# A change to a kernel

A Trainium2 kernel in raw Bass. Each change is traced through the code before it is run; then its result is given, and at the end why.

## The inputs

From the reference program:

~~~python
kernel_name = 'mk_decoder_postln_d1_seqx_r4_c12c78'
~~~

The reference program's inputs, by name, type and shape:

~~~text
x: float32 [16, 112, 256]
ctx_768: float32 [16, 375, 192]
L0_attn_Wq: float32 [256, 256]
L0_attn_Wk: float32 [256, 256]
L0_attn_Wv: float32 [256, 256]
L0_attn_Wfc: float32 [256, 256]
L0_attn_bfc: float32 [256]
L0_attn_gamma: float32 [256]
L0_attn_beta: float32 [256]
L0_xattn_Wq: float32 [256, 256]
L0_xattn_bq: float32 [256]
L0_xattn_Wk: float32 [192, 256]
L0_xattn_bk: float32 [256]
L0_xattn_Wv: float32 [192, 256]
L0_xattn_bv: float32 [256]
L0_xattn_Wo: float32 [256, 256]
L0_xattn_bo: float32 [256]
L0_ffn_w_gate: float32 [704, 256]
L0_ffn_w_up: float32 [704, 256]
L0_ffn_w_down: float32 [256, 704]
~~~

## The kernel

This version passes the check below. Parts that the changes do not touch are left out, as marked.

~~~python
from contextlib import ExitStack
import concourse.bass as bass
from concourse import mybir
F32 = mybir.dt.float32
BF16 = mybir.dt.bfloat16
U32 = mybir.dt.uint32
I32 = mybir.dt.int32
ALU = mybir.AluOpType
ACT = mybir.ActivationFunctionType
X = mybir.AxisListType.X
B, N, D = 16, 112, 256
NK, DC = 375, 192
H, HD = 16, 16
FF, BLK = 704, 16
KC, KP = 3, 125
DK = D // 128
CK = DC // 2
WP, WJ = 88, 8
FT = [(c * 128, min(128, FF - c * 128)) for c in range((FF + 127) // 128)]
TERMS = [(0, 3), (1, 2), (2, 1)]
ROWS = 16 * sum(n for _, n in TERMS)
SHIFT = 3
CLAMP = 10000.0
# ... lines 24 to 29 stand in the diff
FFN_LOOPED = B - 6
def exists(it, s):
    return not isinstance(it, int) or 0 <= s < B
def seq(it, s):
# ... lines 34 to 36 left out
class Steps:
    def __init__(self, base=0):
        self.base, self.n = base, 0
    def next(self):
        self.n += 1
        return self.base + self.n
def decoder_layer(nc, x, ctx_in, Wq, Wk, Wv, Wfc, bfc, gamma, beta, xWq, xbq, xWk, xbk, xWv, xbv, xWo, xbo,
                  w_gate, w_up, w_down, out):
    ctx = ExitStack()
    with ctx:
# ... lines 47 to 49 left out
        def sem(name, credit=0):
            made = ctx.enter_context(nc.semaphore(name))
            if credit:
                credited.append((made, credit))
            return made
        def two(name, credit=0):
            return [sem(f"{name}{p}", credit) for p in range(2)]
        ident = sb("ident", [128, 128])
# ... lines 58 to 60 left out
        heads = sb("heads", [N, B, D])
# ... lines 62 to 64 left out
        xwq, xwo = (sb(n, [128, DK, D]) for n in ("xwq", "xwo"))
        xwk, xwv = (sb(n, [CK, 2, D]) for n in ("xwk", "xwv"))
        bfc_b, gamma_b, beta_b, bo_b = (sb(n, [N, D]) for n in ("bfc_b", "gamma_b", "beta_b", "bo_b"))
        bv_b = sb("bv_b", [KP, D])
        bqT, bkT, bvT = (sb(n, [128, DK]) for n in ("bqT", "bkT", "bvT"))
        wgT, wuT = sb("wgT", [128, DK, FF]), sb("wuT", [128, DK, FF])
        wdT = sb("wdT", [128, len(FT), D])
        causal = sb("causal", [N, N])
        mhalf = sb("mhalf", [128, 1])
        clampc = sb("clampc", [N, 1])
        arena = sb("arena", [128, 12288])
        place = [0]
        def carve(words):
# ... lines 78 to 87 stand in the diff
        prob = [carve(KC * 4 * N).rearrange("p (c n) -> p c n", c=KC) for _ in range(4)]
        place[0] = 0
        hat = [carve(FF) for _ in range(2)]
        hq = [carve(FF) for _ in range(2)]
        fh = [[carve(FF) for _ in range(2)] for _ in range(2)]
        fx = [[carve(D) for _ in range(2)] for _ in range(2)]
        hqT = [carve(len(FT) * N).rearrange("p (c n) -> p c n", n=N) for _ in range(2)]
        att = [carve(D) for _ in range(2)]
        attT = [carve(DK * N).rearrange("p (k n) -> p k n", n=N) for _ in range(2)]
        xq = [carve(D) for _ in range(2)]
        xqT = [carve(DK * N).rearrange("p (k n) -> p k n", n=N) for _ in range(2)]
        yo = [carve(D) for _ in range(2)]
        place[0] = 0
        xs, hs, vs, x1s = ([carve(D)[0:N] for _ in range(4)] for _ in range(4))
        xsT, hT = ([carve(DK * N).rearrange("p (k n) -> p k n", n=N) for _ in range(4)] for _ in range(2))
        qkT = [carve(2 * DK * N).rearrange("p (k n) -> p k n", n=N) for _ in range(4)]
# ... lines 104 to 109 stand in the diff
        rstd = [sb(f"rstd{p}", [N, 2]) for p in range(2)]
        mvy, rstdy = ([sb(f"{n}{p}", [N, 2]) for p in range(2)] for n in ("mvy", "rstdy"))
        cx = [sb(f"cx{p}", [KP, KC, DC]) for p in range(2)]
        cxsum = [sb(f"cxsum{p}", [CK, 2]) for p in range(2)]
        cxT = [sb(f"cxT{p}", [CK, 2, NK]) for p in range(2)]
        parts_flat = [sb(f"parts{p}", [128, 3 * DK * (NK + N)], BF16) for p in range(2)]
        parts = [t[:].rearrange("p (t m k) -> p t m k", t=3, m=DK) for t in parts_flat]
        by_head = [t[:, 0:2 * DK * D].bitcast(F32) for t in parts_flat]
# ... lines 118 to 127 left out
        scale = [sb(f"scale{p}", [128, 2 * 128]) for p in range(2)]
# ... lines 129 to 132 left out
        k_dram = nc.dram_tensor("k_parts", [2, 3, 2, HD, H // 2, NK], BF16).ap()
        q_dram = nc.dram_tensor("q_parts", [2, 3, 2, HD, H // 2, N], BF16).ap()
        floor_dram = nc.dram_tensor("floor_rows", [2, H * N], F32).ap()
        ps = ctx.enter_context(nc.psum_tensor("ps", [128, 8 * 512], F32))
        bank = [ps[:, i * 512:(i + 1) * 512] for i in range(8)]
        self_w, cross_w, ffn_w = sem("self_w"), sem("cross_w"), sem("ffn_w")
        consts = sem("consts")
# ... lines 140 to 146 stand in the diff
        qk_ps, qk_ok, v_ps, v_ok, bfc_ok = sem("qk_ps"), sem("qk_ok"), sem("v_ps"), sem("v_ok"), sem("bfc_ok")
        s_ps, s_masked, s_max, p_ok, pT_ps, pT_ok = (sem(n) for n in ("s_ps", "s_masked", "s_max", "p_ok", "pT_ps", "pT_ok"))
        pv_ps, h_sum, hvar_ok, hroot_ok = (sem(n) for n in ("pv_ps", "h_sum", "hvar_ok", "hroot_ok"))
        h_ok, hT_ps, hT_ok, fc_ps = sem("h_ok"), sem("hT_ps"), sem("hT_ok"), sem("fc_ps")
        x1_sum, x1var_ok, x1root_ok = (sem(n) for n in ("x1_sum", "x1var_ok", "x1root_ok"))
        x1_ok, x1T_ps, x1T_ok = sem("x1_ok"), sem("x1T_ps"), sem("x1T_ok")
        c_in, cT_ps, cT_ok = two("c_in"), sem("cT_ps"), sem("cT_ok")
        k_ps, k_hi, k_rest = sem("k_ps"), sem("k_hi"), sem("k_rest")
        vx_ps, vx_ok, q_ps, q_hi, q_rest = sem("vx_ps"), sem("vx_ok"), sem("q_ps"), sem("q_hi"), sem("q_rest")
        vm_ps, vm_ok = sem("vm_ps"), sem("vm_ok")
        split_ok = sem("split_ok")
        to_dram = [two("to_dram_low"), two("to_dram_high")]
        stacked = [two("stacked_low"), two("stacked_high")]
        sx_ps, sx_max = sem("sx_ps"), sem("sx_max", 3)
        neg_ok, mparts_ok, floor_ok = sem("neg_ok"), sem("mparts_ok"), sem("floor_ok")
        mT_ps, mT_ok = sem("mT_ps"), sem("mT_ok")
        mrow_in, floor_out, floor_in = two("mrow_in", 16), two("floor_out", 16), two("floor_in")
        st_ps, exp_ok, clip_ok = sem("st_ps"), sem("exp_ok", 2), sem("clip_ok")
        prob_free = sem("prob_free", 4)
        oT_ok, o_ps, heads_ok = sem("oT_ok", 1), sem("o_ps"), sem("heads_ok")
        nan_cnt, nan_ps, nan_ok = sem("nan_cnt"), sem("nan_ps"), sem("nan_ok")
        bo_ok = sem("bo_ok")
        att_ok, aT_ps, aT_cp, aT_ok = sem("att_ok"), sem("aT_ps"), sem("aT_cp"), sem("aT_ok")
        wo_ps, x2_sum, x2_ok = sem("wo_ps"), sem("x2_sum"), sem("x2_ok")
        xgrid_ok, xq_ok, xqT_ps, xqT_ok = sem("xgrid_ok"), sem("xq_ok"), sem("xqT_ps"), sem("xqT_ok")
        gate_ps, up_ps, silu_ok, hidden_ok = sem("gate_ps"), sem("up_ps"), sem("silu_ok"), sem("hidden_ok")
        hgrid_ok, hq_ok, hqT_ps, hqT_ok = sem("hgrid_ok"), sem("hq_ok"), sem("hqT_ps"), sem("hqT_ok")
        dn_ps, y_sum, y_ok = sem("dn_ps"), sem("y_sum"), sem("y_ok")
        y_out = two("y_out", 16)
        xvar_ok, xroot_ok, yvar_ok, yroot_ok = sem("xvar_ok"), sem("xroot_ok"), sem("yvar_ok"), sem("yroot_ok")
        block = ctx.enter_context(nc.Block())
        @block.sync
        def _(sp):
            def rows_of(w):
                return w.rearrange("(k p) n -> p k n", p=128)
            sp.dma_start(wq[:], rows_of(Wq)).then_inc(self_w, 16)
            sp.dma_start(wk[:], rows_of(Wk)).then_inc(self_w, 16)
            sp.dma_start(wv[:], rows_of(Wv)).then_inc(self_w, 16)
            sp.dma_start(wfc[:], rows_of(Wfc)).then_inc(self_w, 16)
# ... lines 186 to 194 stand in the diff
            sp.dma_start(xwv[:], xWv.rearrange("(k p) n -> p k n", p=CK)).then_inc(cross_w, 16)
            sp.dma_start(bo_b[:], xbo.partition_broadcast(N)).then_inc(cross_w, 16)
            sp.dma_start(bv_b[:], xbv.partition_broadcast(KP)).then_inc(cross_w, 16)
            for k in range(DK):
                sp.dma_start(bqT[:, k:k + 1], xbq[k * 128:(k + 1) * 128].rearrange("(h d) -> d h", d=HD), allow_slow_non_contiguous=True).then_inc(cross_w, 16)
# ... lines 200 to 208 stand in the diff
                    sp.wait_ge(x1_sum, b - 3)
                    sp.sem_inc(waits_met, 1)
                    sp.dma_start(xs[q], x[b]).then_inc(x_in[q], 16)
            def context(b, u, p):
                sp.dma_start(cx[p][:], ctx_in[b].rearrange("(p c) d -> p c d", c=KC)).then_inc(c_in[p], 16)
            def parts_out(b, u, p, half, first=False):
                sp.wait_ge(split_ok, 4 * b + 3 + half)
                sp.sem_inc(waits_met, 1)
                if not first:
                    sp.wait_ge(stacked[half][p], 16 * 6 * u)
                    sp.sem_inc(waits_met, 1)
                for to, of in ((k_dram, parts[p][:, :, half, 0:NK]), (q_dram, parts[p][:, :, half, NK:NK + N])):
                    sp.dma_start(to[p, :, half].rearrange("t d h k -> (d h) t k"), of).then_inc(to_dram[half][p], 16)
            def stacks_in(b, u, p, half, first=False):
                sp.wait_ge(to_dram[half][p], 32 * (u + 1))
                sp.sem_inc(waits_met, 1)
                if not first:
                    sp.wait_ge(exp_ok, GROUPS * (b - 2) + GROUPS // 2 * (half + 1) + 2)
                    sp.sem_inc(waits_met, 1)
                lo, hi, row = half * H // 2, (half + 1) * H // 2, 0
                for part, times in TERMS:
                    keys_of = k_dram[p, part, half].rearrange("d h k -> d (h k)").unsqueeze(0).broadcast_to([times, HD, H // 2 * NK])
# ... lines 231 to 234 left out
            def rows_in(b, u, p):
                sp.wait_ge(mT_ok, b + 1)
                sp.sem_inc(waits_met, 1)
# ... lines 238 to 240 left out
            def floor_rows(b, u, p, first=False):
                sp.wait_ge(floor_out[p], 16 * (u + 1) + 16)
                sp.sem_inc(waits_met, 1)
                if not first:
                    sp.wait_ge(clip_ok, 4 * b)
                    sp.sem_inc(waits_met, 1)
                sp.dma_start(floor_b[:], floor_dram[p].partition_broadcast(KP)).then_inc(floor_in[p], 16)
            def cross_step(it, s):
# ... lines 249 to 253 left out
                if not static or s + 4 < B:
                    sp.wait_ge(cT_ps, 2 * (it * 2 + s + 3))
                    sp.sem_inc(waits_met, 1)
# ... lines 257 to 285 left out
            with sp.Fori(0, B // 2) as it:
                for p in range(2):
                    b = it * 2 + p
                    sp.wait_ge(y_ok, b + 1)
                    sp.sem_inc(waits_met, 1)
# ... lines 291 to 293 left out
            sp.sem_inc(waits_met, 1)
        @block.tensor
        def _(pe):
            def mm(o, l, r, start=True, stop=True):
                return nc.tensor.matmul(o, l, r, start=start, stop=stop)
# ... lines 299 to 324 stand in the diff
                if exists(it, s + 3):
                    b, u, q = a
                    pe.wait_ge(x_in[q], 16 * (u + 1))
                    if not isinstance(it, int) or s > 0:
                        pe.wait_ge(x1T_ok, b - 3)
                    for k in range(DK):
                        last = turn(bank[0][:, k * N:(k + 1) * N], xs[q][:, k * 128:(k + 1) * 128], ident[0:N, 0:N])
                    last.then_inc(xT_ps, 1)
                if exists(it, s + 2):
                    b, u, q = c
                    pe.wait_ge(qk_ok, b + 1)
                    if not isinstance(it, int) or b > 0:
# ... lines 337 to 340 left out
                if exists(it, s + 1):
# ... lines 342 to 344 left out
                    if not isinstance(it, int) or b > 0:
                        pe.wait_ge(h_sum, b)
                    mm(bank[5][0:N, 0:D], prT[q], vs[q]).then_inc(pv_ps, 1)
                if exists(it, s):
                    b, u, q = e
                    pe.wait_ge(hT_ok, b + 1)
                    if not isinstance(it, int) or b > 0:
# ... lines 352 to 366 left out
                if exists(it, s + 2):
                    b, u, q = c
                    pe.wait_ge(p_ok, b + 1)
                    turn(bank[4][0:N, 0:N], pr[q], ident[0:N, 0:N]).then_inc(pT_ps, 1)
# ... lines 371 to 399 left out
            pe.wait_ge(cross_w, 16 * 11)
            pe.wait_ge(scaled, 9)
# ... lines 402 to 450 left out
            def turn_maxima(b, u, p, first=False):
# ... lines 452 to 455 left out
                pe.sem_inc(waits_met, 1)
                turn(bank[7][0:3 * H, 0:N // 2].bitcast(BF16), mparts[p][:].rearrange("q t h -> q (t h)"), identb[0:N, 0:N])
                turn(bank[7][0:H, 256:256 + N], floor[p][:], ident[0:N, 0:N]).then_inc(mT_ps, 1)
            def heads_of(b, u, p, i):
                pe.wait_ge(clip_ok, 4 * b + i + 1)
                if i == 0:
                    pe.wait_ge(oT_ok, b + 1)
                    pe.wait_ge(vm_ok, min(b + 3, B) if isinstance(b, int) else b + 3)
# ... lines 464 to 553 left out
            for s in range(3):
# ... lines 555 to 570 left out
                if s:
                    pe.wait_ge(vm_ok, s)
                mean_value(1, None, s)
                if s == 0:
# ... lines 575 to 580 stand in the diff
            for h in range(3):
                scores(*seq(0, 1), h)
            cross_step(0, 0)
            with pe.Fori(0, LOOPED // 2) as it:
# ... lines 585 to 594 left out
            def turn_att(b, u, p, first=False):
# ... lines 596 to 598 left out
                for k in range(DK):
                    last = turn(bank[0][:, k * N:(k + 1) * N], att[p][0:N, k * 128:(k + 1) * 128], ident[0:N, 0:N])
# ... lines 601 to 626 left out
            def down(b, u, p, first=False):
# ... lines 628 to 630 left out
                for c, (o, m) in enumerate(FT):
                    last = mm(bank[1][0:N, D:2 * D], hqT[p][0:m, c, :], wdT[0:m, c, :], start=(c == 0), stop=(c == len(FT) - 1))
                last.then_inc(dn_ps, 1)
            def ffn_step(it, s):
# ... lines 635 to 638 left out
                if exists(it, s - 1):
                    down(*seq(it, s - 1), first=isinstance(it, int) and s == 1)
# ... lines 641 to 649 left out
                    ffn_step(it, s)
            for s in range(FFN_LOOPED + 2, B + 1):
                ffn_step(0, s)
        @block.scalar
# ... lines 654 to 670 stand in the diff
                    act.wait_ge(xT_ps, b + 1)
                    copy(xsT[q], bank[0][:, 0:DK * N].rearrange("p (k n) -> p k n", n=N)).then_inc(xT_ok, 1)
                if exists(it, s + 2):
                    b, u, q = seq4(it, s + 2)
# ... lines 675 to 677 left out
                    copy(prT[q], bank[4][0:N, 0:N]).then_inc(pT_ok, 1)
                if exists(it, s + 3):
                    b, u, q = seq4(it, s + 3)
                    act.wait_ge(v_ps, b + 1)
                    copy(vs[q], bank[2][0:N, 0:D]).then_inc(v_ok, 1)
                if exists(it, s + 1):
                    b, u, q = seq4(it, s + 1)
                    act.wait_ge(hT_ps, b + 1)
                    copy(hT[q], bank[6][:, 0:DK * N].rearrange("p (k n) -> p k n", n=N)).then_inc(hT_ok, 1)
                if exists(it, s):
                    b, u, q = seq4(it, s)
                    act.wait_ge(x1T_ps, b + 1)
                    copy(x1T[:, :, bass.ds(b * N, N)], bank[0][:, DK * N:2 * DK * N].rearrange("p (k n) -> p k n", n=N)).then_inc(x1T_ok, 1)
# ... lines 691 to 697 left out
            act.wait_ge(cross_w, 16 * 11)
            act.wait_ge(scaled, 9)
            def context_turned(b, u, p, k):
                act.wait_ge(cT_ps, 2 * b + k + 1)
                nc.scalar.activation(cxT[p][:, k, :], bank[3][0:CK, 0:NK], ACT.Identity, accum_out=cxsum[p][:, k:k + 1]).then_inc(cT_ok, 1)
            def queries_high(b, u, p, first=False):
                act.wait_ge(q_ps, b + 1)
                act.wait_ge(vx_ok, 1 if first else 2 * b - 1)
                for m in range(DK):
                    nc.scalar.activation(parts[p][:, 0, m, NK:NK + N], bank[3][:, D + m * N:D + (m + 1) * N], ACT.Identity,
                                         bias=bqT[:, m:m + 1]).then_inc(q_hi, 1)
# ... lines 709 to 722 left out
            def rows_of_maxima(b, u, p):
# ... lines 724 to 727 left out
                copy(floorT[p][:], bank[7][0:H, 256:256 + N]).then_inc(mT_ok, 1)
            def weights(b, u, p, g):
# ... lines 730 to 733 left out
                nc.scalar.activation(prob[i][0:KP, c, :], bank[4 + g % 2][0:KP, 0:4 * N], ACT.Exp,
                                     accum_out=wsum[:, bass.ds(b * GROUPS + g, 1)]).then_inc(exp_ok, 1)
            def heads_sum(b, u, p):
                act.wait_ge(prob_free, 4 * (b + 1) + 4)
                copy(oT[p][:], bank[6][:, 0:4 * N].rearrange("p (i n) -> p i n", n=N)).then_inc(oT_ok, 1)
# ... lines 739 to 771 left out
            for s in range(3):
                context_turned(*seq(0, s), 0)
                context_turned(*seq(0, s), 1)
                if s < 2:
                    keys_high(*seq(0, s), 0, first=True)
# ... lines 777 to 782 stand in the diff
            with act.Fori(0, LOOPED // 2) as it:
                for s in range(1, 3):
                    cross_step(it, s)
            for s in range(LOOPED + 1, B):
# ... lines 787 to 790 left out
            def ffn_step(it, s):
                if exists(it, s - 1):
                    b, u, p = seq(it, s - 1)
                    act.wait_ge(hqT_ps, b + 1)
                    copy(hqT[p][:, 0:4, :], bank[6][:, 0:4 * N].rearrange("p (c n) -> p c n", n=N))
                    copy(hqT[p][:, 4, :], bank[7][:, 0:N])
                    copy(hqT[p][0:64, 5, :], bank[7][0:64, N:2 * N]).then_inc(hqT_ok, 1)
                if exists(it, s + 2):
                    b, u, p = seq(it, s + 2)
                    act.wait_ge(aT_ps, b + 1)
                    copy(attT[p], bank[0][:, 0:DK * N].rearrange("p (k n) -> p k n", n=N)).then_inc(aT_cp, 1)
                if exists(it, s + 3):
                    b, u, p = seq(it, s + 3)
                    copy(att[p][0:N], heads[:, bass.ds(b, 1), :].rearrange("q b d -> q (b d)")).then_inc(att_ok, 1)
                if exists(it, s + 1):
                    b, u, p = seq(it, s + 1)
                    act.wait_ge(xqT_ps, b + 1)
                    copy(xqT[p], bank[1][:, 0:DK * N].rearrange("p (k n) -> p k n", n=N)).then_inc(xqT_ok, 1)
                    act.wait_ge(gate_ps, b + 1)
                    for u in range(2):
                        last = nc.scalar.activation(hat[p][0:N, u * FF // 2:(u + 1) * FF // 2], bank[2 + u][0:N, 0:FF // 2], ACT.Silu)
# ... lines 812 to 815 left out
                for s in range(2, 4):
                    ffn_step(it, s)
            for s in range(FFN_LOOPED + 2, B + 1):
                ffn_step(0, s)
# ... lines 820 to 887 stand in the diff
                    b, u, q = seq4(it, s)
# ... lines 889 to 908 stand in the diff
                    nc.vector.tensor_scalar(x1[:, b, :], x1s[q], mv_x[q][:, 0:1], rstd_x[q][:, 1:2], ALU.subtract, ALU.mult).then_inc(dve_step, 1)
                    dve.wait_ge(dve_step, steps.next())
# ... lines 911 to 916 stand in the diff
                steps = Steps(it * SS + base)
                for s in range(1, 5):
                    self_step(it, s)
            assert steps.n == SS, steps.n
# ... lines 921 to 928 left out
            def values(b, u, p, chunks, first=False, queries_of=None):
# ... lines 930 to 935 left out
                for n, c in enumerate(chunks):
                    last = nc.vector.tensor_tensor(vx[p][:, c, :, 0:HD], bank[3][0:KP, n * D:(n + 1) * D].rearrange("p (h d) -> p h d", d=HD),
                                                   bv_b[:].rearrange("p (h d) -> p h d", d=HD), ALU.add)
                last.then_inc(vx_ok, 1)
            def queries_rest(b, u, p):
                dve.wait_ge(q_hi, DK * (b + 1))
                for m in range(DK):
                    last = nc.vector.scalar_tensor_tensor(out=rest[p][:, m, NK:NK + N], in0=bank[3][:, D + m * N:D + (m + 1) * N], scalar=bqT[:, m:m + 1],
                                                          in1=parts[p][:, 0, m, NK:NK + N], op0=ALU.add, op1=ALU.subtract)
                last.then_inc(q_rest, 1)
            def keys_rest(b, u, p, m, first=False):
# ... lines 947 to 949 left out
                nc.vector.scalar_tensor_tensor(out=rest[p][:, m, 0:NK], in0=bank[3][:, 0:NK], scalar=bkT[:, m:m + 1],
                                               in1=parts[p][:, 0, m, 0:NK], op0=ALU.add, op1=ALU.subtract).then_inc(k_rest, 1)
            def maxima(b, u, p, *hs):
                for h in hs:
                    dve.wait_ge(sx_ps, H * b + h + 1)
                    nc.vector.tensor_reduce(nmx[p][:, H + h:H + h + 1], bank[h % 3][0:N, 0:NK], X, ALU.max, negate=True).then_inc(sx_max, 1)
            def shifts(b, u, p):
# ... lines 957 to 960 left out
                dve.wait_ge(dve_step, steps.next())
                nc.vector.tensor_tensor(nmx[p][:, H:2 * H], nmx[p][:, 0:H], mparts[p][:, 0, :], ALU.subtract).then_inc(dve_step, 1)
                dve.wait_ge(dve_step, steps.next())
                nc.vector.tensor_copy(mparts[p][:, 1, :], nmx[p][:, H:2 * H]).then_inc(dve_step, 1)
                dve.wait_ge(dve_step, steps.next())
                nc.vector.tensor_tensor(mparts[p][:, 2, :], nmx[p][:, H:2 * H], mparts[p][:, 1, :], ALU.subtract).then_inc(mparts_ok, 1)
# ... lines 967 to 972 left out
            def heads_out(b, u, p):
                dve.wait_ge(o_ps, b + 1)
                o4 = bank[7][0:N, :].rearrange("q (h e) -> q h e", e=32)
                nc.vector.reciprocal(rden[p][:], o4[:, :, HD]).then_inc(dve_step, 1)
                dve.wait_ge(dve_step, steps.next())
                nc.vector.tensor_tensor(heads[:, bass.ds(b, 1), :].rearrange("q b (h d) -> q (b h) d", d=HD), o4[:, :, 0:HD],
                                        rden[p][:].unsqueeze(2).broadcast_to([N, H, HD]), ALU.mult).then_inc(heads_ok, 1)
# ... lines 980 to 1044 left out
            nc.vector.tensor_reduce(flag[:, B * GROUPS:B * GROUPS + 1], bank[0][:, 0:B * GROUPS], X, ALU.max).then_inc(dve_step, 1)
            dve.wait_ge(dve_step, steps.next())
# ... lines 1047 to 1052 left out
            def ffn_step(it, s):
                if exists(it, s + 1):
                    b, u, p = seq(it, s + 1)
                    nb = D // BLK
                    grid(steps, N, of_row(b), scale[p][0:N, 0:nb], scale[p][0:N, nb:2 * nb], fx[p][0][0:N], fx[p][1][0:N]).then_inc(xgrid_ok, 1)
                if exists(it, s + 2):
                    b, u, p = seq(it, s + 2)
                    nc.vector.tensor_copy(vmean[p][:, :, :], vmeanT[:, :, bass.ds(b, 1)]).then_inc(dve_step, 1)
                    dve.wait_ge(dve_step, steps.next())
                    dve.wait_ge(aT_cp, b + 1)
                    dve.sem_inc(waits_met, 1)
# ... lines 1064 to 1067 left out
                if exists(it, s):
                    b, u, p = seq(it, s)
                    nb = FF // BLK
                    lo = 2 * D // BLK
                    grid(steps, N, hat[p][0:N], scale[p][0:N, lo:lo + nb], scale[p][0:N, lo + nb:lo + 2 * nb], fh[p][0][0:N], fh[p][1][0:N]).then_inc(hgrid_ok, 1)
                if exists(it, s + 2):
                    b, u, p = seq(it, s + 2)
                    dve.wait_ge(wo_ps, b + 1)
                    nc.vector.tensor_tensor(of_row(b), bank[0][0:N, DK * N:DK * N + D], of_row(b), ALU.add).then_inc(x2_sum, 1)
                    dve.wait_ge(x2_sum, b + 1)
                    dve.sem_inc(waits_met, 1)
                    centre(steps, st6[p], mv[p], of_row(b)).then_inc(xvar_ok, 1)
                if exists(it, s - 1):
# ... lines 1081 to 1085 left out
                    nc.vector.tensor_tensor(yo[p][0:N], bank[1][0:N, D:2 * D], of_row(b), ALU.add).then_inc(y_sum, 1)
                    dve.wait_ge(y_sum, b + 1)
                    centre(steps, st6[p], mvy[p], yo[p][0:N]).then_inc(yvar_ok, 1)
                if exists(it, s + 2):
                    b, u, p = seq(it, s + 2)
                    dve.wait_ge(xroot_ok, b + 1)
                    nc.vector.tensor_scalar(of_row(b), of_row(b), mv[p][:, 0:1], rstd[p][:, 1:2], ALU.subtract, ALU.mult).then_inc(x2_ok, 1)
# ... lines 1093 to 1100 left out
                if exists(it, s - 1):
                    b, u, p = seq(it, s - 1)
                    dve.wait_ge(yroot_ok, b + 1)
                    nc.vector.tensor_scalar(yo[p][0:N], yo[p][0:N], mvy[p][:, 0:1], rstdy[p][:, 1:2], ALU.subtract, ALU.mult).then_inc(y_ok, 1)
                if exists(it, s + 2):
                    dve.wait_ge(x2_ok, it * 2 + s + 3)
                if exists(it, s + 1):
                    dve.wait_ge(hidden_ok, it * 2 + s + 2)
                    dve.sem_inc(waits_met, 1)
# ... lines 1110 to 1122 left out
        def _(pool):
            for free, credit in credited:
                pool.sem_inc(free, credit)
            steps = Steps()
            for t in (ident, identb, causal):
                nc.gpsimd.memset(t[:], 0.0).then_inc(pool_step, 1)
                pool.wait_ge(pool_step, steps.next())
            for t in (ident, identb):
                nc.gpsimd.affine_select(out=t[:], in_=t[:], compare_op=ALU.not_equal, fill=1.0, base=0, pattern=[[-1, 128]], channel_multiplier=1).then_inc(pool_step, 1)
                pool.wait_ge(pool_step, steps.next())
            nc.gpsimd.affine_select(out=causal[:], in_=causal[:], compare_op=ALU.is_ge, fill=-3e38, base=0, pattern=[[-1, N]], channel_multiplier=1).then_inc(pool_step, 1)
            pool.wait_ge(pool_step, steps.next())
            nc.gpsimd.memset(mhalf[:], -0.5).then_inc(pool_step, 1)
            pool.wait_ge(pool_step, steps.next())
            nc.gpsimd.memset(clampc[:], -CLAMP).then_inc(pool_step, 1)
            pool.wait_ge(pool_step, steps.next())
            nc.gpsimd.memset(ones[:], 1.0).then_inc(pool_step, 1)
            pool.wait_ge(pool_step, steps.next())
            for p in range(2):
                nc.gpsimd.memset(vx[p][:], 0.0).then_inc(pool_step, 1)
                pool.wait_ge(pool_step, steps.next())
                nc.gpsimd.memset(vx[p][:, :, :, HD:HD + 1], 1.0).then_inc(pool_step, 1)
                pool.wait_ge(pool_step, steps.next())
            nc.gpsimd.memset(flag[:, B * GROUPS:], 0.0).then_inc(consts, 1)
            base = steps.n
            def root(steps, mean_var, to):
                pool.sem_inc(waits_met, 1)
                nc.gpsimd.tensor_scalar(to[:, 0:1], mean_var[:, 1:2], EPS, None, ALU.add).then_inc(pool_step, 1)
                pool.wait_ge(pool_step, steps.next())
                return nc.gpsimd.tensor_tensor(to[:, 1:2], to[:, 0:1], mhalf[0:N, :], ALU.pow)
            pool.wait_ge(self_w, 16 * 7)
            def self_step(it, s):
# ... lines 1155 to 1162 left out
                if exists(it, s + 3):
                    b, u, q = seq4(it, s + 3)
                    pool.wait_ge(xT_ps, b + 1)
                    pool.sem_inc(waits_met, 1)
                    nc.gpsimd.tensor_tensor(xs[q], xs[q], bfc_b[:], ALU.add).then_inc(bfc_ok, 1)
# ... lines 1168 to 1179 left out
            def split(b, u, p, first=False):
                if not first:
                    for half in range(2):
                        pool.wait_ge(to_dram[half][p], 32 * u)
                        pool.sem_inc(waits_met, 1)
                for lo, hi, m in ((0, NK, 0), (NK, NK + N, 0), (NK, NK + N, 1), (0, NK, 1)):
# ... lines 1186 to 1189 left out
                    pool.sem_inc(waits_met, 1)
                    nc.gpsimd.tensor_copy(parts[p][:, 1, m, lo:hi], rest[p][:, m, lo:hi]).then_inc(pool_step, 1)
                    pool.wait_ge(pool_step, steps.next())
                    nc.gpsimd.tensor_tensor(parts[p][:, 2, m, lo:hi], rest[p][:, m, lo:hi], parts[p][:, 1, m, lo:hi], ALU.subtract).then_inc(split_ok, 1)
# ... lines 1194 to 1196 left out
            pool.wait_ge(cross_w, 16 * 11)
            nc.gpsimd.tensor_tensor(x1[:], x1[:], bo_b[:].unsqueeze(1).broadcast_to([N, B, D]), ALU.add).then_inc(bo_ok, 1)
# ... lines 1199 to 1205 left out
            def rescale(grid_ok, b, values, scales, to):
                pool.wait_ge(grid_ok, b + 1)
                pool.sem_inc(waits_met, 1)
                blocks = lambda a: a.rearrange("p (b e) -> p b e", e=BLK)
                nb = values.free_size() // BLK
# ... lines 1211 to 1261 left out
~~~

## The check

Each version is built for the chip and then run in the instruction-level simulator with its race detector on. The run must end, and the outputs must be finite and agree with the reference within bounds. A version can fail by a data race, a semaphore race, a deadlock, NaN or inf, wrong values, a read of memory that it has not written, or a refusal by the build. The simulator fills memory that was never written with NaN and refuses most reads of bytes that still belong to an earlier tile.

## Change 1, to the kernel above

~~~diff
--- before.py
+++ after.py
@@ -24,6 +24,8 @@
 EPS = 1e-5
 GROUPS = 4 * KC
 ROUNDER = 1.5 * 2.0 ** 22
+W_STEPS, W_CHUNKS = 10, B
+FREE = (0, 1, 2, 4, 5, 7)
 TWO_ONES = 1.0 + 0x3F80 * 2.0 ** -23
 LOOPED = B - 6
 SELF_LOOPED = B - 4
@@ -78,10 +80,6 @@
             place[0] += words
             assert place[0] <= 12288
             return arena[:, place[0] - words:place[0]]
-        raw_g = carve(WJ * D).rearrange("p (j k) -> p j k", k=D)
-        raw_u = carve(WJ * D).rearrange("p (j k) -> p j k", k=D)
-        raw_d = carve(2 * FF).rearrange("p (j k) -> p j k", k=FF)
-        tmp = [carve(WJ * D) for _ in range(3)]
         place[0] = 0
         kst_words = [carve(H * NK // 2) for _ in range(2)]
         kst = [w.bitcast(BF16).rearrange("p (h k) -> p h k", k=NK) for w in kst_words]
@@ -104,6 +102,10 @@
         sc, pr, prT = ([carve(N)[0:N] for _ in range(4)] for _ in range(3))
         row, st_h, st_x = ([carve(6)[0:N] for _ in range(4)] for _ in range(3))
         mv_h, rstd_h, mv_x, rstd_x = ([carve(2)[0:N] for _ in range(4)] for _ in range(4))
+        raw_gu = heads[0:WP].rearrange("p b d -> p (b d)")
+        raw_d_words = carve(2 * FF)
+        raw_d = raw_d_words.rearrange("p (j k) -> p j k", k=FF)
+        tmp = [carve(FF) for _ in range(2)]
         rest = [sb(f"rest{p}", [128, DK, NK + N]) for p in range(2)]
         st6 = [sb(f"st6{p}", [N, 6]) for p in range(2)]
         mv = [sb(f"mv{p}", [N, 2]) for p in range(2)]
@@ -140,7 +142,7 @@
         waits_met = sem("waits_met")
         dve_step = sem("dve_step")
         pool_step = sem("pool_step")
-        w_quant, w_turned, w_kept = sem("w_quant"), sem("w_turned"), sem("w_kept")
+        w_step, w_turned, w_kept = sem("w_step"), sem("w_turned"), sem("w_kept")
         scaled = sem("scaled")
         stacks_one = sem("stacks_one")
         x_in, xT_ps, xT_ok = [sem(f"x_in{i}") for i in range(4)], sem("xT_ps"), sem("xT_ok")
@@ -186,9 +188,8 @@
             sp.dma_start(bfc_b[:], bfc.partition_broadcast(N)).then_inc(self_w, 16)
             sp.dma_start(gamma_b[:], gamma.partition_broadcast(N)).then_inc(self_w, 16)
             sp.dma_start(beta_b[:], beta.partition_broadcast(N)).then_inc(self_w, 16)
-            sp.dma_start(raw_g[0:WP], w_gate.rearrange("(j p) k -> p j k", p=WP)).then_inc(ffn_w, 16)
-            sp.dma_start(raw_u[0:WP], w_up.rearrange("(j p) k -> p j k", p=WP)).then_inc(ffn_w, 16)
-            sp.dma_start(raw_d, w_down.rearrange("(j p) k -> p j k", p=128)).then_inc(ffn_w, 16)
+            for b in range(4):
+                sp.dma_start(xs[b], x[b]).then_inc(x_in[b], 16)
             sp.dma_start(by_head[0].rearrange("p (k n) -> p k n", k=DK), rows_of(xWq)).then_inc(cross_w, 16)
             sp.dma_start(xwo[:], rows_of(xWo)).then_inc(cross_w, 16)
             sp.dma_start(by_head[1][0:CK].rearrange("p (k n) -> p k n", k=2), xWk.rearrange("(k p) n -> p k n", p=CK)).then_inc(cross_w, 16)
@@ -200,9 +201,9 @@
             sp.dma_start(bvT[:], xbv.rearrange("(k p) -> p k", p=128), allow_slow_non_contiguous=True).then_inc(cross_w, 16)
             for k in range(DK):
                 sp.dma_start(bkT[:, k:k + 1], xbk[k * 128:(k + 1) * 128].rearrange("(h d) -> d h", d=HD), allow_slow_non_contiguous=True).then_inc(cross_w, 16)
-            sp.wait_ge(w_kept, 14)
-            for b in range(4):
-                sp.dma_start(xs[b], x[b]).then_inc(x_in[b], 16)
+            for w, of in enumerate((w_gate, w_up)):
+                sp.dma_start(raw_gu[:, w * WJ * D:(w + 1) * WJ * D].rearrange("p (j k) -> p j k", k=D), of.rearrange("(j p) k -> p j k", p=WP)).then_inc(ffn_w, 16)
+            sp.dma_start(raw_d, w_down.rearrange("(j p) k -> p j k", p=128)).then_inc(ffn_w, 16)
             with sp.Fori(0, B // 4 - 1) as it:
                 for s in range(4, 8):
                     b, u, q = seq4(it, s)
@@ -299,26 +300,6 @@
             def turn(o, i, idt):
                 return nc.tensor.transpose(o, i, idt)
             pe.wait_ge(consts, 1)
-            n = 0
-            for w, raw in enumerate((raw_g, raw_u)):
-                pe.wait_ge(w_quant, w + 1)
-                for k in range(DK):
-                    for jh in range(2):
-                        if n >= 8:
-                            pe.wait_ge(w_kept, n - 7)
-                        for j in range(4):
-                            last = turn(bank[n % 8][:, j * WP:(j + 1) * WP], raw[0:WP, jh * 4 + j, k * 128:(k + 1) * 128], ident[0:WP, 0:WP])
-                        last.then_inc(w_turned, 1)
-                        n += 1
-            pe.wait_ge(w_quant, 3)
-            for c, (o, m) in enumerate(FT):
-                if n >= 8:
-                    pe.wait_ge(w_kept, n - 7)
-                for j in range(2):
-                    last = turn(bank[n % 8][0:m, j * 128:(j + 1) * 128], raw_d[:, j, o:o + m], ident[:, :])
-                last.then_inc(w_turned, 1)
-                n += 1
-            pe.wait_ge(w_kept, 14)
             pe.wait_ge(self_w, 16 * 7)
             def self_step(it, s):
                 a, c, d, e = (seq4(it, s + n) for n in (3, 2, 1, 0))
@@ -575,6 +556,25 @@
                     keys_gone(s, 1)
                     values(*seq(0, 0), (0, 1))
                     pe.wait_ge(vx_ok, 2)
+            pe.wait_ge(w_step, W_STEPS * W_CHUNKS)
+            n = 0
+            for w in range(2):
+                raw = raw_gu[:, w * WJ * D:(w + 1) * WJ * D].rearrange("p (j k) -> p j k", k=D)
+                for k in range(DK):
+                    for jh in range(2):
+                        if n >= 6:
+                            pe.wait_ge(w_kept, n - 5)
+                        for j in range(4):
+                            last = turn(bank[FREE[n % 6]][:, j * WP:(j + 1) * WP], raw[:, jh * 4 + j, k * 128:(k + 1) * 128], ident[0:WP, 0:WP])
+                        last.then_inc(w_turned, 1)
+                        n += 1
+            for c, (o, m) in enumerate(FT):
+                pe.wait_ge(w_kept, n - 5)
+                for j in range(2):
+                    last = turn(bank[FREE[n % 6]][0:m, j * 128:(j + 1) * 128], raw_d[:, j, o:o + m], ident[:, :])
+                last.then_inc(w_turned, 1)
+                n += 1
+            pe.wait_ge(w_kept, 14)
             for h in range(H):
                 scores(*seq(0, 0), h)
             turn_maxima(*seq(0, 0), first=True)
@@ -654,17 +654,6 @@
         def _(act):
             def copy(o, i):
                 return nc.scalar.copy(o, i)
-            n = 0
-            for w, WT in enumerate((wgT, wuT)):
-                for k in range(DK):
-                    for jh in range(2):
-                        act.wait_ge(w_turned, n + 1)
-                        copy(WT[:, k, jh * 352:(jh + 1) * 352], bank[n % 8][:, 0:352]).then_inc(w_kept, 1)
-                        n += 1
-            for c, (o, m) in enumerate(FT):
-                act.wait_ge(w_turned, n + 1)
-                copy(wdT[0:m, c, :], bank[n % 8][0:m, 0:D]).then_inc(w_kept, 1)
-                n += 1
             def self_step(it, s):
                 if exists(it, s + 3):
                     b, u, q = seq4(it, s + 3)
@@ -777,6 +766,17 @@
                     queries_high(*seq(0, s), first=True)
                     keys_high(*seq(0, s), 1, first=True)
                     mean_value(*seq(0, s))
+            n = 0
+            for w, WT in enumerate((wgT, wuT)):
+                for k in range(DK):
+                    for jh in range(2):
+                        act.wait_ge(w_turned, n + 1)
+                        copy(WT[:, k, jh * 352:(jh + 1) * 352], bank[FREE[n % 6]][:, 0:352]).then_inc(w_kept, 1)
+                        n += 1
+            for c, (o, m) in enumerate(FT):
+                act.wait_ge(w_turned, n + 1)
+                copy(wdT[0:m, c, :], bank[FREE[n % 6]][0:m, 0:D]).then_inc(w_kept, 1)
+                n += 1
             floor_of(*seq(0, 0))
             rows_of_maxima(*seq(0, 0))
             cross_step(0, 0)
@@ -820,68 +820,97 @@
         @block.vector
         def _(dve):
             def grid(steps, P, src, sc_, rs, t0, t1):
-                nb = src.free_size() // BLK
-                blocks = lambda a: a.rearrange("p (b e) -> p b e", e=BLK)
-                v = nc.vector
-                v.tensor_reduce(sc_, blocks(src), X, ALU.max, apply_absolute_value=True).then_inc(dve_step, 1)
+                scale_of(P, src, sc_).then_inc(dve_step, 1)
                 dve.wait_ge(dve_step, steps.next())
-                v.tensor_scalar(sc_, sc_, 1.0 / 6.0, 1e-12, ALU.mult, ALU.max).then_inc(dve_step, 1)
+                guard(sc_).then_inc(dve_step, 1)
                 dve.wait_ge(dve_step, steps.next())
-                v.reciprocal(rs, sc_).then_inc(dve_step, 1)
+                nc.vector.reciprocal(rs, sc_).then_inc(dve_step, 1)
                 dve.wait_ge(dve_step, steps.next())
-                v.tensor_scalar(rs, rs, 1.0 - 2.0 ** -22, None, ALU.mult).then_inc(dve_step, 1)
+                nudge(rs).then_inc(dve_step, 1)
                 dve.wait_ge(dve_step, steps.next())
-                v.tensor_tensor(blocks(t0), blocks(src), rs.unsqueeze(2).broadcast_to([P, nb, BLK]), ALU.mult).then_inc(dve_step, 1)
+                by_block(P, t0, src, rs).then_inc(dve_step, 1)
                 dve.wait_ge(dve_step, steps.next())
-                v.tensor_scalar(t1.bitcast(U32), t0.bitcast(U32), 0x7F800000, None, ALU.bitwise_and).then_inc(dve_step, 1)
+                power(t1, t0).then_inc(dve_step, 1)
                 dve.wait_ge(dve_step, steps.next())
-                v.tensor_scalar(t1, t1, 1.0, ROUNDER, ALU.max, ALU.mult).then_inc(dve_step, 1)
+                rounder(t1).then_inc(dve_step, 1)
                 dve.wait_ge(dve_step, steps.next())
-                v.tensor_tensor(t0, t0, t1, ALU.add).then_inc(dve_step, 1)
+                nc.vector.tensor_tensor(t0, t0, t1, ALU.add).then_inc(dve_step, 1)
                 dve.wait_ge(dve_step, steps.next())
-                return v.tensor_tensor(t0, t0, t1, ALU.subtract)
+                return nc.vector.tensor_tensor(t0, t0, t1, ALU.subtract)
+            def scale_of(P, src, sc_):
+                return nc.vector.tensor_reduce(sc_, src.rearrange("p (b e) -> p b e", e=BLK), X, ALU.max, apply_absolute_value=True)
+            def guard(sc_):
+                return nc.vector.tensor_scalar(sc_, sc_, 1.0 / 6.0, 1e-12, ALU.mult, ALU.max)
+            def nudge(rs):
+                return nc.vector.tensor_scalar(rs, rs, 1.0 - 2.0 ** -22, None, ALU.mult)
+            def by_block(P, to, src, factors):
+                return nc.vector.tensor_tensor(to.rearrange("p (b e) -> p b e", e=BLK), src.rearrange("p (b e) -> p b e", e=BLK),
+                                               factors.unsqueeze(2).broadcast_to([P, factors.free_size(), BLK]), ALU.mult)
+            def power(to, a):
+                return nc.vector.tensor_scalar(to.bitcast(U32), a.bitcast(U32), 0x7F800000, None, ALU.bitwise_and)
+            def rounder(e):
+                return nc.vector.tensor_scalar(e, e, 1.0, ROUNDER, ALU.max, ALU.mult)
             steps = Steps()
-            dve.wait_ge(ffn_w, 48)
-            for n, (raw, P, L) in enumerate(((raw_g, WP, WJ * D), (raw_u, WP, WJ * D), (raw_d, 128, 2 * FF))):
-                flat = raw[0:P].rearrange("p j k -> p (j k)")
-                s = scale[0][0:P, 0:L // BLK]
-                r = scale[1][0:P, 0:L // BLK]
-                grid(steps, P, flat, s, r, tmp[0][0:P, 0:L], tmp[1][0:P, 0:L]).then_inc(dve_step, 1)
-                dve.wait_ge(dve_step, steps.next())
-                nc.vector.tensor_tensor(flat.rearrange("p (b e) -> p b e", e=BLK), tmp[0][0:P, 0:L].rearrange("p (b e) -> p b e", e=BLK),
-                                        s.unsqueeze(2).broadcast_to([P, L // BLK, BLK]), ALU.mult).then_inc(w_quant, 1)
-                dve.wait_ge(w_quant, n + 1)
-            dve.wait_ge(cross_w, 16 * 11)
             dve.wait_ge(consts, 1)
-            for w, P, factor, raw in ((xwq, 128, HD ** -0.5, by_head[0]), (xwk, CK, 1.0, by_head[1])):
-                for km in range(2 * DK):
-                    columns = slice(km * 128, (km + 1) * 128)
-                    nc.vector.tensor_scalar(w[:].rearrange("p k n -> p (k n)")[:, columns].rearrange("p (d h) -> p h d", d=HD),
-                                            raw[0:P, columns].rearrange("p (h d) -> p h d", d=HD), factor, None, ALU.mult).then_inc(scaled, 1)
-            nc.vector.tensor_scalar(bqT[:], bqT[:], HD ** -0.5, None, ALU.mult).then_inc(scaled, 1)
             def centre(steps, stats, mean_var, y):
                 nc.vector.bn_stats(stats[:], y).then_inc(dve_step, 1)
                 dve.wait_ge(dve_step, steps.next())
                 dve.sem_inc(waits_met, 1)
                 return nc.vector.bn_aggr(mean_var[:], stats[:])
             dve.wait_ge(self_w, 16 * 7)
+            def chunk(it, s):
+                if not isinstance(it, int):
+                    return raw_gu[:, bass.ds((it * 4 + s + 3) * D, D)], WP, it * 4 + s + 1
+                if s in (-1, 0):
+                    return raw_gu[:, (s + 1) * 2 * D:(s + 2) * 2 * D], WP, s + 1
+                if s in (B - 3, B - 2):
+                    return raw_d_words[:, (s - B + 3) * FF:(s - B + 4) * FF], 128, s + 1
+                return None
             def self_step(it, s):
+                part = chunk(it, s)
+                if part:
+                    w, P, c = part
+                    done = c * W_STEPS
+                    words = w.free_size()
+                    nb = words // BLK
+                    sc_, rs, t0, t1 = scale[0][0:P, 0:nb], scale[0][0:P, nb:2 * nb], tmp[0][0:P, 0:words], tmp[1][0:P, 0:words]
+                    if s == -1:
+                        dve.wait_ge(ffn_w, 48)
+                    else:
+                        dve.wait_ge(w_step, done)
+                    dve.sem_inc(waits_met, 1)
+                    scale_of(P, w, sc_).then_inc(w_step, 1)
                 if exists(it, s + 2):
                     b, u, q = seq4(it, s + 2)
                     dve.wait_ge(s_ps, b + 1)
                     nc.vector.scalar_tensor_tensor(out=sc[q], in0=bank[3][0:N, 0:N], scalar=D ** -0.5, in1=causal[:],
                                                    op0=ALU.mult, op1=ALU.add).then_inc(s_masked, 1)
+                if part:
+                    dve.wait_ge(w_step, done + 1)
+                    guard(sc_).then_inc(w_step, 1)
+                if exists(it, s + 2):
                     dve.wait_ge(s_masked, b + 1)
                     nc.vector.tensor_reduce(row[q][:, 0:1], sc[q], X, ALU.max, negate=True).then_inc(s_max, 1)
+                if part:
+                    dve.wait_ge(w_step, done + 2)
+                    nc.vector.reciprocal(rs, sc_).then_inc(w_step, 1)
                 if exists(it, s + 1):
                     b, u, q = seq4(it, s + 1)
                     dve.wait_ge(p_ok, b + 1)
                     nc.vector.reciprocal(row[q][:, 2:3], row[q][:, 1:2]).then_inc(dve_step, 1)
+                if part:
+                    dve.wait_ge(w_step, done + 3)
+                    nudge(rs).then_inc(w_step, 1)
+                if exists(it, s + 1):
                     dve.wait_ge(dve_step, steps.next())
                     dve.wait_ge(pv_ps, b + 1)
                     dve.wait_ge(v_ok, b + 1)
                     nc.vector.scalar_tensor_tensor(out=hs[q], in0=bank[5][0:N, 0:D], scalar=row[q][:, 2:3], in1=vs[q],
                                                    op0=ALU.mult, op1=ALU.add).then_inc(h_sum, 1)
+                if part:
+                    dve.wait_ge(w_step, done + 4)
+                    by_block(P, t0, w, rs).then_inc(w_step, 1)
+                if exists(it, s + 1):
                     dve.wait_ge(h_sum, b + 1)
                     centre(steps, st_h[q], mv_h[q], hs[q]).then_inc(hvar_ok, 1)
                 if exists(it, s):
@@ -889,20 +918,38 @@
                     dve.wait_ge(fc_ps, b + 1)
                     dve.wait_ge(bfc_ok, b + 1)
                     nc.vector.tensor_tensor(x1s[q], bank[7][0:N, 0:D], xs[q], ALU.add).then_inc(x1_sum, 1)
+                if part:
+                    dve.wait_ge(w_step, done + 5)
+                    power(t1, t0).then_inc(w_step, 1)
+                if exists(it, s):
                     dve.wait_ge(x1_sum, b + 1)
                     centre(steps, st_x[q], mv_x[q], x1s[q]).then_inc(x1var_ok, 1)
+                if part:
+                    dve.wait_ge(w_step, done + 6)
+                    rounder(t1).then_inc(w_step, 1)
                 if exists(it, s + 1):
                     b, u, q = seq4(it, s + 1)
                     dve.wait_ge(hroot_ok, b + 1)
                     nc.vector.tensor_scalar(hs[q], hs[q], mv_h[q][:, 0:1], rstd_h[q][:, 1:2], ALU.subtract, ALU.mult).then_inc(dve_step, 1)
+                if part:
+                    dve.wait_ge(w_step, done + 7)
+                    nc.vector.tensor_tensor(t0, t0, t1, ALU.add).then_inc(w_step, 1)
+                if exists(it, s + 1):
                     dve.wait_ge(dve_step, steps.next())
                     nc.vector.tensor_tensor(hs[q], hs[q], gamma_b[:], ALU.mult).then_inc(dve_step, 1)
+                if part:
+                    dve.wait_ge(w_step, done + 8)
+                    nc.vector.tensor_tensor(t0, t0, t1, ALU.subtract).then_inc(w_step, 1)
+                if exists(it, s + 1):
                     dve.wait_ge(dve_step, steps.next())
                     nc.vector.tensor_tensor(hs[q], hs[q], beta_b[:], ALU.add).then_inc(h_ok, 1)
                 if exists(it, s + 3):
                     b, u, q = seq4(it, s + 3)
                     dve.wait_ge(qk_ps, b + 1)
                     nc.vector.tensor_copy(qkT[q], bank[1][:, 0:4 * N].rearrange("p (k n) -> p k n", n=N)).then_inc(qk_ok, 1)
+                if part:
+                    dve.wait_ge(w_step, done + 9)
+                    by_block(P, w, t0, sc_).then_inc(w_step, 1)
                 if exists(it, s):
                     b, u, q = seq4(it, s)
                     dve.wait_ge(x1root_ok, b + 1)
@@ -911,6 +958,13 @@
                     nc.vector.tensor_scalar(x1s[q], x1s[q], mv_x[q][:, 0:1], rstd_x[q][:, 1:2], ALU.subtract, ALU.mult).then_inc(x1_ok, 1)
             for s in range(-3, 1):
                 self_step(0, s)
+            dve.wait_ge(cross_w, 16 * 11)
+            for w, P, factor, raw in ((xwq, 128, HD ** -0.5, by_head[0]), (xwk, CK, 1.0, by_head[1])):
+                for km in range(2 * DK):
+                    columns = slice(km * 128, (km + 1) * 128)
+                    nc.vector.tensor_scalar(w[:].rearrange("p k n -> p (k n)")[:, columns].rearrange("p (d h) -> p h d", d=HD),
+                                            raw[0:P, columns].rearrange("p (h d) -> p h d", d=HD), factor, None, ALU.mult).then_inc(scaled, 1)
+            nc.vector.tensor_scalar(bqT[:], bqT[:], HD ** -0.5, None, ALU.mult).then_inc(scaled, 1)
             base = steps.base + steps.n
             SS = 24
             with dve.Fori(0, SELF_LOOPED // 4) as it:
~~~

### Trace

1. Hunks in order.
- Constants: `W_STEPS, W_CHUNKS = 10, B` and `FREE = (0, 1, 2, 4, 5, 7)`.
- Arena: raw_g, raw_u, raw_d and three wide tmp leave the first overlay. raw_gu becomes a view of heads; raw_d and two tmp of FF words are carved after the self-phase tiles.
- Semaphores: w_quant goes, w_step comes.
- SP: the x loads of sequences 0..3 move first and lose their w_kept wait; the three ffn_w loads follow the cross_w loads.
- PE: the weight turns move from the start to after the three-step cross prologue, on six banks.
- ACT: the fourteen copies move likewise.
- DVE: grid is split into helpers, quantization is spread over self_step, and the xwq/xwk/bqT scaling follows self steps -3..0.

2. Arena space. xs, hs, vs, x1s take 16*256 = 4096 words; xsT and hT take 8*224, giving 5888; qkT takes 4*448, giving 7680; sc, pr, prT take 12*112, giving 9024; row and the two stats take 72, giving 9096; the mv and rstd tiles take 32, giving 9128. raw_d is 9128..10536, and tmp is 10536..11240 and 11240..11944. The assert at 12288 holds. The self tiles share no word with the new ones.

3. raw_gu shape. heads is [112, 16, 256]; heads[0:88] flattened is [88, 4096], and the two halves are 8*256 = 2048 columns each. The source `of.rearrange("(j p) k -> p j k", p=WP)` is 88 by 8 by 256. raw_d is 2*704 on 128 partitions. All DMA shapes match.

4. Does every weight column get exactly one chunk? s=-1 gives columns 0..511, c=0. s=0 gives 512..1023, c=1. The loop has 12//4 = 3 trips with s=1..4: it=0,s=1 starts at 4*256 with c=2; it=1,s=2 starts at 9*256 with c=7; it=2,s=4 starts at 15*256 with c=13. That covers all 16 columns of 256. s=13 and s=14 give the two FF halves of raw_d, c=14 and 15. The tail loop itself is in left-out lines 921 to 928, but the self phase must run s up to 15 to finish the sixteen sequences. Chunks are multiples of BLK=16 and begin on row boundaries, so the blocks equal the old ones.

5. w_step. Per chunk the increments are scale_of, guard, reciprocal, nudge, by_block, power, rounder, add, subtract, by_block: ten. The waits are done, done+1, ..., done+9. The first chunk waits `ffn_w, 48`, from three DMAs of 16. At c=7 the waits run 70..79, and the last chunk ends at 160, which is the PE's `W_STEPS * W_CHUNKS`. Only DVE increments, and each increment follows a wait on the previous one, so no wait can be met by another increment.

6. Vector hazards without a wait? The Trainium skill says a same-engine read after write needs a semaphore. Every op of a chunk waits for its predecessor, and the next scale_of waits for the final by_block. Reuse of scale[0], t0 and t1 is therefore covered. The widest scale use is 44+44 = 88 of 256 columns, and tmp needs 704 of 704. The interleaved self ops touch other words.

7. Does splitting the `if exists` blocks leave b or q stale? The part block binds w, P, c and no b or q. After guard, b is still that of s+2; after nudge and by_block it is that of s+1; after power it is that of s. The later s+1, s+3 and s blocks rebind. dve_step increments remain 24 for four self steps: six each (reciprocal, two centres, two of the hs ops, one before the x1s op). `base = steps.base + steps.n` is taken after the moved scaling, which increments only scaled, so the shorter setup count is followed.

8. Scaling moved. It makes 4+4+1 = 9 increments; PE and ACT wait for 9 only after their self phases. The DVE reaches it after steps -3..0, which ask nothing of the cross phase. cross_w loads have no printed wait before them. No cycle, and by_head is still read before parts are written, since the parts writers stand behind `scaled, 9`.

9. x loads without w_kept. xs used to overlap raw_g and tmp; that overlay is gone, so nothing earlier touches those words.

10. PE bank reuse. n runs 0..13 (8 gate/up groups, 6 of FT). n=6 uses FREE[0]=0 and waits w_kept 1; n=7 waits 2; n=13 uses FREE[1] and waits 8, which is the copy of n=7 out of the same bank. ACT uses the same index. Outputs are [128, 4*88=352] and [m, 256], wholly written before each copy.

11. Are the six banks idle before n=0? Printed prologue consumers (cxT, queries, keys, values) read bank 3. The mean value's bank is in left-out lines; heads_of waits vm_ok before it writes bank 6, which points at bank 6, also excluded. Self-phase readers: DVE's last read of bank 7 precedes the values op whose `vx_ok, 2` the PE waits for, and ACT's last bank 0 copy precedes its context copies on ACT's strict FIFO. The passing code then writes banks 0..2 in scores at this same point. Banks 4, 5 and 7 had their last self reads by engines whose later work the PE awaits.

12. Deadlock from ACT's order? ACT blocks on w_turned after its prologue and before floor_of. PE must have issued everything ACT's prologue needs before this point: in the old order only scores and turn_maxima stood between, and turn_maxima reads floor, which ACT produces only after its prologue. w_step 160 needs only DVE self work, which is finished before the values op that the PE awaited. No cycle.

13. Do cross buffers overwrite raw_d early? kst takes 2*3000 = 6000 words, and prob starts at 6000: prob[2] is 8688..10032 and prob[3] 10032..11376, overlapping raw_d and tmp. The exp writes are on ACT after its fourteen w_turned waits, so the PE reads have ended; the PE itself waited for DVE's last step. The kst DMAs end at word 6000, below 9128. This suspicion closes.

14. heads overwritten? heads_out waits o_ps from PE, which follows `pe.wait_ge(w_kept, 14)`. The same wait orders wgT, wuT and wdT for the FFN matmuls. Data are safe.

15. Weighing: no fault is found. The riskiest access is the exp write into prob[2] and prob[3] over raw_d, closed by `act.wait_ge(w_turned, n + 1)` up to 14. Some doubt stays with mean_value's left-out bank and the dynamic slices. The forecast is that the version passes.

Verdict before the run: it passes the check (chance of passing: 87 in 100).

### Result

The version passed the check.

## Why change 1 passed

A near version deadlocked:

~~~text
DeadlockException: Deadlock detected!
simulate(): machine quiescent with 15 timeline(s) still parked — deadlock:
  Core 0: DVE waits for an instruction of its own.
  The program has branches, so an instruction said to be still to come may never run.
  Core 0: DVE is stuck at I-4624 (Reciprocal, kernel.py:895): w_step (Sem107) is 151 and must be >= 152. DVE I-4624 (Reciprocal, kernel.py:895) would add 1, but DVE is stuck at it; 7 more instructions would add to it.
  Core 0: PL is stuck at I-6278 (EventSemaphore, just before kernel.py:1203): hvar_ok (Sem131) is 15 and must be 
~~~

From that version to this one:

~~~diff
--- before.py
+++ after.py
@@ -886,7 +886,8 @@
                     nc.vector.scalar_tensor_tensor(out=sc[q], in0=bank[3][0:N, 0:N], scalar=D ** -0.5, in1=causal[:],
                                                    op0=ALU.mult, op1=ALU.add).then_inc(s_masked, 1)
-                    if part:
-                        dve.wait_ge(w_step, done + 1)
-                        guard(sc_).then_inc(w_step, 1)
+                if part:
+                    dve.wait_ge(w_step, done + 1)
+                    guard(sc_).then_inc(w_step, 1)
+                if exists(it, s + 2):
                     dve.wait_ge(s_masked, b + 1)
                     nc.vector.tensor_reduce(row[q][:, 0:1], sc[q], X, ALU.max, negate=True).then_inc(s_max, 1)
~~~

The easiest place to break was the ten-step `w_step` chain threaded through `self_step`, because a chunk and a sequence stage do not exist for the same values of `s`. `chunk(0, 14)` returns the second half of `raw_d_words`, since `B - 2` is 14. `exists(0, 16)` is false, so the `s + 2` stage is absent there. The passing version puts `guard(sc_).then_inc(w_step, 1)` under its own `if part:`, so it runs anyway.

The near version nested that wait and increment inside `if exists(it, s + 2):`. At `s` 14, `done` is 150. `scale_of` brings `w_step` to 151, guard is skipped, and the reciprocal waits for `done + 2`, which is 152. The message gives exactly this: "w_step (Sem107) is 151 and must be >= 152", with DVE stuck at its own Reciprocal. Eight ops remain from that point, the stuck one and the "7 more". `hvar_ok` stays at 15 because the centre for sequence 15 comes later on the same queue.

The deciding rule comes from the code: each `done + k` wait needs all k earlier increments of that chunk, whichever stages exist. At `s` 13 `exists(0, 15)` holds, so only the last chunk exposes the nesting.

On a chip. No chip run of this version is shown, and a pass in the simulator leaves that open.

The trace in hindsight. The forecast was right. Step 5 decided it by counting ten increments per chunk up to 160. It did not set `if part` against `exists(it, s + 2)` at `s` 14, the one trip where the nesting matters; step 7 looked at the split blocks only for stale `b` and `q` and for the `dve_step` count.

Step 9 is false in "xs used to overlap raw_g and tmp". xs takes words 0..1023, and the old tmp began at 4096 + 1408 = 5504, so xs overlapped raw_g alone.

Step 4 rested on the left-out tail loop and step 11 on the left-out bank of `mean_value`. The pass shows no fault in either under the simulator; it does not print the bank.

To carry over. When a counted chain of semaphore steps is interleaved with optional pipeline stages, check at the first and last trips that each increment of the chain sits under the chain's own condition and not under a stage's.
